# Residual stack of dynamic depthwise and sign-binarized dense convolutions with group normalization

A Trainium2 kernel in raw Bass, and a series of changes to it. Each change is traced through the code, then its result is given.

For each of eight samples the kernel keeps all 32 channels in `y` in SBUF and runs three depthwise layers, with one dense layer on signs between the first and the second. In a depthwise layer VectorE, TensorE and ScalarE turn group statistics into per-sample taps, `copy_predicated` spreads the taps into `w_center` and `w_halo`, and TensorE accumulates center and halo matmuls in six PSUM banks, which VectorE adds back onto `y`. The SP and GpSimd queues copy halo rows, and GpSimd corrects their borders. For the dense layer ScalarE writes FP8 signs, which travel through DRAM into a parity layout and return as FP16 sums. Every order between engines, and between dependent instructions of one engine other than TensorE, comes from explicit semaphores such as `acc_full`, `acc_free`, `spread_ready` and the `link` helpers.

## The inputs

The reference program's inputs, by name, type and shape:

~~~text
x: float32 [8, 32, 384, 384]
L0_conv_w1: float32 [32, 128]
L0_conv_b1: float32 [128]
L0_conv_w2: float32 [128, 288]
L0_conv_b2: float32 [288]
L1_conv_W: float32 [32, 32, 3, 3]
L2_conv_w1: float32 [32, 128]
L2_conv_b1: float32 [128]
L2_conv_w2: float32 [128, 288]
L2_conv_b2: float32 [288]
L3_conv_w1: float32 [32, 128]
L3_conv_b1: float32 [128]
L3_conv_w2: float32 [128, 288]
L3_conv_b2: float32 [288]
~~~

## The kernel

This version passes the check below.

~~~python
from contextlib import ExitStack
import numpy as np
import concourse.bass as bass
from concourse import mybir
from concourse.alu_op_type import AluOpType as ALU
ACT = mybir.ActivationFunctionType
AX = mybir.AxisListType
F32 = mybir.dt.float32
F16 = mybir.dt.float16
F8 = mybir.dt.float8e4
U8 = mybir.dt.uint8
B, C, H, W = 8, 32, 384, 384
HID = 128
TAPS = 9
S = 16
R = 8
CH = 1
P = S * CH * R
HV = C // CH
G = H // R
WS = W // S
N = G * WS
THIRDS = 3
KN = N // THIRDS
LAYERS = 4
DENSE = 1
DEPTHWISE = [0, 2, 3]
ND = len(DEPTHWISE)
GN_EPS = 1e-5
PAIRS = C // 2
BATCH_PAIRS = 2
BATCHES = PAIRS // BATCH_PAIRS
BATCH_CH = 2 * BATCH_PAIRS
HALO_SLOTS = 3
W_CHUNKS = 2
TOP, BOTTOM, LEFT, RIGHT, CORNERS, ONES_ROW = 0, 16, 32, 40, 48, 52
HALF = P // 2
SP_COPIES = 8
POOL_COPIES = 8
SUBS = 32
WINDOWS = 6
WROWS = G // WINDOWS
WN = WROWS * WS
PITCH = WS + 1
PLANE = (WROWS + 2) * PITCH
STAGED = (G + 2) * PITCH
GROUPS = 4
D_SLOTS = 3
D_HALVES = 2
D_CH = C // D_HALVES
A_HALO = 0
A_W = A_HALO + HALO_SLOTS * BATCH_PAIRS * N * 4
A_JUNK = A_W + W_CHUNKS * (BATCH_CH + BATCH_PAIRS) * P * 4
A_STAGE = A_JUNK + N * 2
A_END = A_STAGE + 2 * (BATCH_CH * STAGED + 4)
SIGN_BYTES = SUBS * PLANE + 64
A_SIGN = 0
A_DSTAGE = A_SIGN + 2 * SIGN_BYTES
A_D = A_DSTAGE + SUBS * WN * 2
A_DENSE_END = A_D + D_SLOTS * D_CH * WN * 2
ARENA = max(A_END, A_DENSE_END)
STAGE_BYTES = BATCH_CH * STAGED + 4
C_ONES = 0
C_SEL = C_ONES + P
C_OUTSIDE = C_SEL + ND * P
C_INSIDE = C_OUTSIDE + 4
C_DENSE = C_INSIDE + 4
C_KEPT = C_DENSE + 16 * TAPS
C_MASKS = C_KEPT
M_TY, M_TX = 3 * R, 3 * P
MASKS = 2 * (M_TY + M_TX) + 1
C_ALL = C_MASKS + MASKS
def places():
    p = np.arange(P)
    center = [(q % R, q // R) for q in p]
    halo = {}
    for base in (0, HALF):
        for j in range(S):
            halo[base + TOP + j] = (-1, j)
            halo[base + BOTTOM + j] = (R, j)
        for i in range(R):
            halo[base + LEFT + i] = (i, -1)
            halo[base + RIGHT + i] = (i, S)
        for n, at in enumerate(((-1, -1), (-1, S), (R, -1), (R, S))):
            halo[base + CORNERS + n] = at
    return center, halo
def shape_constants():
    center, halo = places()
    cst = np.zeros((P, C_ALL), np.float32)
    cst[:, C_ONES:C_ONES + P] = 1.0 / (2 * P)
    for n in range(ND):
        cst[n, C_SEL + n * P:C_SEL + (n + 1) * P] = 1.0
    def taps_masks(at, place, first):
        ty = cst[:, first:first + M_TY].reshape(P, 3, R)
        tx = cst[:, first + M_TY:first + M_TY + M_TX].reshape(P, 3, S, R)
        y, x = place
        for t in range(3):
            for i in range(R):
                ty[at, t, i] = y - i == t - 1
            for j in range(S):
                tx[at, t, j, :] = x - j == t - 1
        cst[:, first:first + M_TY] = ty.reshape(P, -1)
        cst[:, first + M_TY:first + M_TY + M_TX] = tx.reshape(P, -1)
    for p in range(P):
        taps_masks(p, center[p], C_MASKS)
    second = C_MASKS + M_TY + M_TX
    for p, place in halo.items():
        taps_masks(p, place, second)
    for base in (0, HALF):
        at = base + ONES_ROW
        cst[at, second:second + R] = 1.0
        cst[at, second + M_TY:second + M_TY + P] = 1.0
        cst[at, C_MASKS + MASKS - 1] = 1.0
    outside = np.zeros((P, 4), np.float32)
    for p, (y, x) in halo.items():
        outside[p] = [y < 0, y >= R, x < 0, x >= S]
    cst[:, C_OUTSIDE:C_OUTSIDE + 4] = outside
    cst[:, C_INSIDE:C_INSIDE + 4] = 1.0 - outside
    dense = np.zeros((P, 2, 2, 4, 3, 3), np.float32)
    for q in range(P):
        a, b = q // 64, q // 32 % 2
        for a_out in range(2):
            for b_out in range(2):
                for kind in range(4):
                    di = (1 if a_out else -1) if kind in (1, 3) else 0
                    dj = (1 if b_out else -1) if kind in (2, 3) else 0
                    dy, dx = 2 * di + a - a_out, 2 * dj + b - b_out
                    if abs(dy) <= 1 and abs(dx) <= 1:
                        dense[q, a_out, b_out, kind, dy + 1, dx + 1] = 1.0
    cst[:, C_DENSE:C_KEPT] = dense.reshape(P, -1)
    return cst
def act_channels(s, li):
    if li == 0:
        return [c for c in range(C) if c % BATCH_CH < 2] if s == 0 else list(range(C - 2))
    return list(range(C - 1)) if li == 2 else []
def dve_channels(s, li):
    return [c for c in range(C) if c not in act_channels(s, li)]
def stat_count(channels, s, li):
    return sum(len(channels(t, m)) for t in range(s + 1) for m in range(ND) if (t, m) <= (s, li))
def conv_preact_kernel(nc, x, w1, b1, w2, b2, w_dense, consts, out):
    ctx = ExitStack()
    with ctx:
        def sb(name, shape, dt):
            return ctx.enter_context(nc.sbuf_tensor(name, shape, dt))
        def sem(name):
            return ctx.enter_context(nc.semaphore(name))
        y = sb("y", [P, HV, N], F32)
        arena = sb("arena", [P, ARENA // 4], F32)
        cst = sb("cst", [P, C_KEPT], F32)
        masks = sb("masks", [P, MASKS], U8)
        w1_sb = sb("w1_sb", [HID, ND, C], F32)
        w2_sb = sb("w2_sb", [HID, ND, C * TAPS], F32)
        b1_sb = sb("b1_sb", [HID, ND], F32)
        b2_sb = sb("b2_sb", [P, C * TAPS], F32)
        wd_center = sb("wd_center", [P, P], F8)
        wd_side = sb("wd_side", [P, 2, 2, 3, 32], F8)
        mean = sb("mean", [P, C], F32)
        nvar = sb("nvar", [P, C], F32)
        gmean = sb("gmean", [P, C], F32)
        dev = sb("dev", [P, C], F32)
        spread = sb("spread", [P, C], F32)
        var = sb("var", [P, C], F32)
        std = sb("std", [P, C], F32)
        rstd = sb("rstd", [P, C], F32)
        newton = sb("newton", [P, C], F32)
        pooled = sb("pooled", [P, C], F32)
        fill = sb("fill", [P, 4, PAIRS], F32)
        hid_sum = sb("hid_sum", [HID, 1], F32)
        hidden = sb("hidden", [HID, P], F32)
        taps = sb("taps", [P, C, TAPS], F32)
        halo_taps = sb("halo_taps", [P, PAIRS, TAPS], F32)
        tap_sum = sb("tap_sum", [P, PAIRS], F32)
        shift = sb("shift", [P, PAIRS], F32)
        dense_stats = sb("dense_stats", [P, C, WINDOWS, 6], F32)
        sum0 = sb("sum0", [P, C], F32)
        neg_mean = sb("neg_mean", [P, PAIRS], F32)
        acc = ctx.enter_context(nc.psum_tensor("acc", [P, 8, 512], F32))
        signs = nc.dram_tensor("signs", [P, C, STAGED], F8, kind="Internal").ap()
        dense_out = nc.dram_tensor("dense_out", [WINDOWS, P, C, WN], F16, kind="Internal").ap()
        def part(start, size, dt):
            return arena[:, start // 4:(start + size) // 4].bitcast(dt)
        halo = arena[:, A_HALO // 4:A_W // 4].rearrange("p (k q n) -> p k q n", k=HALO_SLOTS, q=BATCH_PAIRS)
        w_all = arena[:, A_W // 4:A_JUNK // 4]
        w_center = w_all[:, 0:W_CHUNKS * BATCH_CH * P].rearrange("p (k c m) -> p k c m", k=W_CHUNKS, c=BATCH_CH)
        w_halo = w_all[:, W_CHUNKS * BATCH_CH * P:].rearrange("p (k q m) -> p k q m", k=W_CHUNKS, q=BATCH_PAIRS)
        junk = part(A_JUNK, 2 * N, F8).rearrange("p (k n) -> p k n", k=2)
        stage_bytes = part(A_STAGE, 2 * STAGE_BYTES, F8)
        stage = [stage_bytes[:, k * STAGE_BYTES:k * STAGE_BYTES + BATCH_CH * STAGED]
                 .rearrange("p (c g w) -> p c g w", c=BATCH_CH, w=PITCH) for k in range(2)]
        sign_in = [part(A_SIGN + k * SIGN_BYTES, SIGN_BYTES, F8) for k in range(2)]
        d_stage = part(A_DSTAGE, SUBS * WN * 2, F16).rearrange("p (u n) -> p u n", u=SUBS)
        d_in = part(A_D, D_SLOTS * D_CH * WN * 2, F16).rearrange("p (k c n) -> p k c n", k=D_SLOTS, c=D_CH)
        raw = dense_stats[:].rearrange("p c w s -> p (c w s)")[:, 0:C * TAPS]
        raw_masks = arena[:, A_STAGE // 4:A_STAGE // 4 + MASKS]
        ones = cst[:, C_ONES:C_ONES + P]
        ps_gmean = acc[:, 6, 0:C]
        ps_half = acc[:, 6, C:2 * C]
        ps_var = acc[:, 5, 0:C]
        ps_sign = acc[:, 6, 3 * C:3 * C + PAIRS]
        ps_taps = acc[:, 7, 0:C * TAPS]
        spread_c = acc[:, 7, C * TAPS:C * TAPS + BATCH_CH * 3 * R].rearrange("p (c x i) -> p c x i", x=3, i=R)
        spread_h = acc[:, 7, C * TAPS + BATCH_CH * 3 * R:C * TAPS + (BATCH_CH + BATCH_PAIRS) * 3 * R]\
            .rearrange("p (q x i) -> p q x i", x=3, i=R)
        params_in = sem("params_in")
        dense_in = sem("dense_in")
        cleared = sem("cleared")
        masks_ready = sem("masks_ready")
        setup_done = sem("setup_done")
        loaded = [sem(f"loaded{b}") for b in range(BATCHES)]
        stored = [sem(f"stored{b}") for b in range(BATCHES)]
        act_stat = sem("act_stat")
        dve_stat = sem("dve_stat")
        means_ready = sem("means_ready")
        spread_ready = sem("spread_ready")
        group_var_ready = sem("group_var_ready")
        var_ready = sem("var_ready")
        std_ready = sem("std_ready")
        fill_ready = sem("fill_ready")
        hidden_ready = sem("hidden_ready")
        taps_ready = sem("taps_ready")
        center_ready = sem("center_ready")
        halo_w_ready = sem("halo_w_ready")
        acc_full = [sem(f"acc_full{k}") for k in range(THIRDS)]
        acc_free = [sem(f"acc_free{k}") for k in range(THIRDS)]
        halo_sides = [sem(f"halo_sides{k}") for k in range(HALO_SLOTS)]
        halo_corners = [sem(f"halo_corners{k}") for k in range(HALO_SLOTS)]
        border_done = sem("border_done")
        ring_ready = sem("ring_ready")
        stage_clean = sem("stage_clean")
        sum0_ready = sem("sum0_ready")
        neg_sum_ready = sem("neg_sum_ready")
        neg_seen = sem("neg_seen")
        sign_ready = sem("sign_ready")
        sign_out = [sem(f"sign_out{k}") for k in range(2)]
        sign_loaded = [sem(f"sign_loaded{k}") for k in range(2)]
        dense_full = sem("dense_full")
        dense_seen = sem("dense_seen")
        d_written = [sem(f"d_written{k}") for k in range(2)]
        d_loaded = [sem(f"d_loaded{k}") for k in range(D_SLOTS)]
        d_added = sem("d_added")
        d_added_last = sem("d_added_last")
        dve_link = sem("dve_link")
        act_link = sem("act_link")
        pool_link = sem("pool_link")
        LINEAR = [(TOP, S, 7, R, -WS), (BOTTOM, S, 0, R, WS), (LEFT, R, (S - 1) * R, 1, -1), (RIGHT, R, 0, 1, 1)]
        CORNER = [(CORNERS, 1, P - 1, 1, -WS - 1), (CORNERS + 1, 1, R - 1, 1, -WS + 1),
                  (CORNERS + 2, 1, (S - 1) * R, 1, WS - 1), (CORNERS + 3, 1, 0, 1, WS + 1)]
        def copy_halo(eng, kinds, bt, done):
            slot, first = bt % HALO_SLOTS, bt % BATCHES * BATCH_CH
            for row, n, source, step, move in kinds:
                size = N - abs(move)
                d0, s0 = max(-move, 0), max(move, 0)
                for odd in range(2):
                    at = odd * HALF + row
                    eng.dma_start(
                        halo[at:at + n, slot, :, d0:d0 + size],
                        y[source:source + (n - 1) * step + 1:step, first + odd:first + odd + 3:2, s0:s0 + size])\
                        .then_inc(done[slot], 16)
        def wait_halo_source(eng, bt):
            d, b = bt // BATCHES, bt % BATCHES
            s, li = d // ND, d % ND
            if bt >= HALO_SLOTS:
                eng.wait_ge(acc_full[THIRDS - 1], 2 * BATCH_PAIRS * (bt - HALO_SLOTS + 1))
            if li == 0:
                eng.wait_ge(loaded[b], 16 * (s + 1))
            elif li == 1:
                eng.wait_ge(d_added, (s + 1) * (WINDOWS * D_HALVES - 1))
                eng.wait_ge(d_added_last, s + 1)
                eng.wait_ge(ring_ready, s + 1)
            else:
                eng.wait_ge(acc_free[THIRDS - 1], (d - 1) * PAIRS + (b + 1) * BATCH_PAIRS)
        block = ctx.enter_context(nc.Block())
        @block.sync
        def _(sp):
            def load(s, b):
                at = slice(b * BATCH_CH, (b + 1) * BATCH_CH)
                sp.dma_start(y[:, at, :].rearrange("p c n -> p (c n)"),
                             x[s, :, at].rearrange("p c g w -> p (c g w)")).then_inc(loaded[b], 16)
            def store(s, b):
                at = slice(b * BATCH_CH, (b + 1) * BATCH_CH)
                sp.wait_ge(acc_free[THIRDS - 1], ((s * ND + ND - 1) * BATCHES + b + 1) * BATCH_PAIRS)
                sp.dma_start(out[s, :, at].rearrange("p c g w -> p (c g w)"),
                             y[:, at, :].rearrange("p c n -> p (c n)")).then_inc(stored[b], 16)
            def halos(bt):
                wait_halo_source(sp, bt)
                copy_halo(sp, LINEAR, bt, halo_sides)
            def write_signs(s, b):
                sp.wait_ge(sign_ready, s * PAIRS + (b + 1) * BATCH_PAIRS)
                src = stage_bytes[:, (b % 2) * STAGE_BYTES:(b % 2) * STAGE_BYTES + BATCH_CH * STAGED]
                for i in range(R):
                    to = (i % 2) * 64 + (i // 2) * S
                    sp.dma_start(signs[to:to + S, b * BATCH_CH:(b + 1) * BATCH_CH, :].rearrange("p c n -> p (c n)"),
                                 src[i:i + (S - 1) * R + 1:R, :]).then_inc(sign_out[b % 2], 16)
            def load_signs(s, w):
                done = s * WINDOWS + w
                if w >= 2:
                    sp.wait_ge(dense_full, 4 * GROUPS * (done - 1))
                for a in range(2):
                    for b in range(2):
                        q, p2 = 64 * a + 32 * b, 64 * a + b
                        sp.dma_start(
                            sign_in[w % 2][q:q + 32, 0:SUBS * PLANE].rearrange("p (u n) -> p u n", u=SUBS),
                            signs[p2:p2 + 63:2, :, w * WROWS * PITCH:w * WROWS * PITCH + PLANE]
                            .rearrange("u c n -> c u n")).then_inc(sign_loaded[w % 2], 16)
            def load_dense(s, w):
                for k in range(2):
                    sp.wait_ge(d_written[k], 64 * (s * WINDOWS + w + 1))
                for half in range(D_HALVES):
                    n = w * D_HALVES + half
                    if n >= D_SLOTS:
                        sp.wait_ge(d_added, s * (WINDOWS * D_HALVES - 1) + n - D_SLOTS + 1)
                    for i in range(R):
                        p2 = (i % 2) * 64 + (i // 2) * S
                        sp.dma_start(
                            d_in[i:i + (S - 1) * R + 1:R, n % D_SLOTS].rearrange("p c n -> p (c n)"),
                            dense_out[w, p2:p2 + S, half * D_CH:(half + 1) * D_CH, :].rearrange("p c n -> p (c n)"))\
                            .then_inc(d_loaded[n % D_SLOTS], 16)
            for b in range(BATCHES):
                load(0, b)
            sp.wait_ge(cleared, 3)
            for bt in range(HALO_SLOTS):
                halos(bt)
            for s in range(B):
                first = s * ND * BATCHES
                for b in range(BATCHES):
                    if b + HALO_SLOTS < BATCHES:
                        halos(first + b + HALO_SLOTS)
                    if b > 0:
                        write_signs(s, b - 1)
                write_signs(s, BATCHES - 1)
                sp.wait_ge(acc_full[THIRDS - 1], 2 * (s * ND + 1) * PAIRS)
                for k in range(2):
                    sp.wait_ge(sign_out[k], 16 * R * (BATCHES // 2) * (s + 1))
                load_signs(s, 0)
                load_signs(s, 1)
                for w in range(WINDOWS):
                    if w + 2 < WINDOWS:
                        load_signs(s, w + 2)
                    load_dense(s, w)
                first += BATCHES
                for b in range(HALO_SLOTS):
                    halos(first + b)
                for b in range(BATCHES):
                    halos(first + b + HALO_SLOTS)
                first += BATCHES
                for b in range(BATCHES):
                    store(s, b)
                    if s < B - 1:
                        if b > 0:
                            sp.wait_ge(stored[b - 1], 16 * (s + 1))
                            load(s + 1, b - 1)
                        if b == BATCHES - 1:
                            sp.wait_ge(stored[b], 16 * (s + 1))
                            load(s + 1, b)
                    if b + HALO_SLOTS < BATCHES or s < B - 1:
                        halos(first + b + HALO_SLOTS)
            for b in range(BATCHES):
                sp.wait_ge(stored[b], 16 * B)
        @block.gpsimd
        def _(pool):
            nc.gpsimd.memset(arena[:, A_HALO // 4:A_W // 4], 1.0).then_inc(cleared, 1)
            nc.gpsimd.memset(arena[:, A_W // 4:A_JUNK // 4], 0.0).then_inc(cleared, 1)
            nc.gpsimd.memset(b2_sb[:], 0.0).then_inc(cleared, 1)
            pool.wait_ge(cleared, 3)
            pool.wait_ge(masks_ready, 1)
            nc.gpsimd.memset(arena[:, A_STAGE // 4:(A_STAGE + 2 * STAGE_BYTES) // 4], 0.0).then_inc(stage_clean, 1)
            links = [0]
            def corners(bt):
                wait_halo_source(pool, bt)
                copy_halo(pool, CORNER, bt, halo_corners)
            def border(bt):
                d, b = bt // BATCHES, bt % BATCHES
                slot, turn = bt % HALO_SLOTS, bt // HALO_SLOTS + 1
                pool.wait_ge(fill_ready, d + 1)
                pool.wait_ge(halo_sides[slot], 16 * SP_COPIES * turn)
                pool.wait_ge(halo_corners[slot], 16 * POOL_COPIES * turn)
                for kinds in ((0, 1), (2, 3)):
                    for q in range(BATCH_PAIRS):
                        of = halo[:, slot, q]
                        by_patch = of.rearrange("p (g w) -> p g w", w=WS)
                        strips = (of[:, 0:WS], of[:, N - WS:N], by_patch[:, :, 0], by_patch[:, :, WS - 1])
                        for kind in kinds:
                            pair = b * BATCH_PAIRS + q
                            fix = nc.gpsimd.tensor_scalar(
                                strips[kind], strips[kind], cst[:, C_INSIDE + kind:C_INSIDE + kind + 1],
                                fill[:, kind, pair:pair + 1], ALU.mult, ALU.add)
                    if kinds[0] == 0:
                        fix.then_inc(pool_link, 1)
                        links[0] += 1
                        pool.wait_ge(pool_link, links[0])
                fix.then_inc(border_done, 1)
            for bt in range(HALO_SLOTS):
                corners(bt)
            for s in range(B):
                for li in range(ND):
                    first = (s * ND + li) * BATCHES
                    if li == 1:
                        for n in range(WINDOWS * D_HALVES - 1):
                            w, half = n // D_HALVES, n % D_HALVES
                            uses = s * (WINDOWS * D_HALVES // D_SLOTS) + n // D_SLOTS + 1
                            pool.wait_ge(d_loaded[n % D_SLOTS], 16 * R * uses)
                            at = y[:, half * D_CH:(half + 1) * D_CH, w * WN:(w + 1) * WN]
                            nc.gpsimd.tensor_tensor(at, d_in[:, n % D_SLOTS], at, ALU.add).then_inc(d_added, 1)
                        for b in range(HALO_SLOTS):
                            corners(first + b)
                    if li == 1 or s == 0 and li == 0:
                        border(first)
                        border(first + 1)
                    else:
                        border(first + 1)
                    if li == 2 and s < B - 1:
                        nc.gpsimd.memset(arena[:, A_STAGE // 4:(A_STAGE + 2 * STAGE_BYTES) // 4], 0.0)\
                            .then_inc(stage_clean, 1)
                    follows = li == 1 or li == 2 and s < B - 1
                    for b in range(BATCHES):
                        if b + HALO_SLOTS < BATCHES or follows:
                            corners(first + b + HALO_SLOTS)
                        if b + 2 < BATCHES or b + 2 == BATCHES and follows:
                            border(first + b + 2)
        @block.scalar
        def _(act):
            act.dma_start(cst[:], consts[:, 0:C_KEPT]).then_inc(params_in, 16)
            act.dma_start(raw_masks, consts[:, C_MASKS:C_ALL]).then_inc(params_in, 16)
            with nc.allow_non_contiguous_dma(reason="once, 16 KB each"):
                for n in range(ND):
                    act.dma_start(w1_sb[:, n, :], w1[n].rearrange("c m -> m c")).then_inc(params_in, 16)
                    act.dma_start(w2_sb[:, n, :], w2[n]).then_inc(params_in, 16)
                    act.dma_start(b1_sb[:, n:n + 1], b1[n].rearrange("(m a) -> m a", a=1)).then_inc(params_in, 16)
            for q in range(4):
                act.dma_start(raw[q * C:(q + 1) * C, :], w_dense).then_inc(dense_in, 16)
            act.wait_ge(cleared, 3)
            for n in range(ND):
                act.dma_start(b2_sb[n:n + 1, :], b2[n].rearrange("(a m) -> a m", a=1)).then_inc(params_in, 16)
            links = [0]
            def link(ins):
                ins.then_inc(act_link, 1)
                links[0] += 1
                act.wait_ge(act_link, links[0])
            def channel_stats(c):
                link(nc.scalar.activation(junk[:, 0], y[:, c, :], ACT.Identity, scale=1.0 / N,
                                          accum_out=mean[:, c:c + 1], saturate=False))
                nc.scalar.activation(junk[:, 1], y[:, c, :], ACT.Square, bias=mean[:, c:c + 1], scale=-1.0,
                                     accum_out=nvar[:, c:c + 1], saturate=False).then_inc(act_stat, 1)
            def x_stats(s):
                for c in act_channels(s, 0):
                    act.wait_ge(loaded[c // BATCH_CH], 16 * (s + 1))
                    channel_stats(c)
            def root(d):
                act.wait_ge(var_ready, d + 1)
                nc.scalar.activation(std[:], var[:], ACT.Sqrt).then_inc(std_ready, 1)
            def pair_sum(s, g):
                act.wait_ge(acc_free[THIRDS - 1], s * ND * PAIRS + g + 1)
                for c in (2 * g, 2 * g + 1):
                    last = nc.scalar.activation(junk[:, c % 2], y[:, c, :], ACT.Identity, scale=1.0 / N,
                                                accum_out=sum0[:, c:c + 1], saturate=False)
                last.then_inc(sum0_ready, 1)
                if g == 0:
                    act.wait_ge(sum0_ready, s * PAIRS + 1)
            def pair_signs(s, g):
                act.wait_ge(neg_sum_ready, s * PAIRS + g + 1)
                nc.scalar.activation(neg_mean[:, g:g + 1], ps_sign[:, g:g + 1], ACT.Copy, scale=-1.0)\
                    .then_inc(neg_seen, 1)
                act.wait_ge(neg_seen, s * PAIRS + g + 1)
                b = g // BATCH_PAIRS
                if g % BATCH_PAIRS == 0:
                    act.wait_ge(stage_clean, s + 1)
                    if s * BATCHES + b >= 2:
                        act.wait_ge(sign_out[b % 2], 16 * R * ((s * BATCHES + b) // 2))
                for c in range(2):
                    to = stage[b % 2][:, g % BATCH_PAIRS * 2 + c, 1:1 + G, 0:WS]
                    last = nc.scalar.activation(to, y[:, 2 * g + c, :].rearrange("p (g w) -> p g w", w=WS),
                                                ACT.Sign, bias=neg_mean[:, g:g + 1], saturate=False)
                last.then_inc(sign_ready, 1)
            def dense(s):
                for w in range(WINDOWS):
                    for bi in range(GROUPS):
                        n = (s * WINDOWS + w) * GROUPS + bi
                        half = bi // 2
                        if bi % 2 == 0:
                            act.wait_ge(d_written[half], 64 * (s * WINDOWS + w))
                        for part_ in range(2):
                            act.wait_ge(dense_full, 4 * n + 2 * (part_ + 1))
                            bank = 4 * (n % 2) + 2 * part_
                            to = d_stage[:, bi * 8 + part_ * 4:bi * 8 + part_ * 4 + 4, :]
                            nc.scalar.activation(to.rearrange("p u n -> p (u n)"), acc[:, bank:bank + 2, 0:KN],
                                                 ACT.Copy).then_inc(dense_seen, 1)
                        if bi % 2 == 1:
                            act.wait_ge(dense_seen, 2 * (n + 1))
                            for a in range(2):
                                for b in range(2):
                                    q, p2 = 64 * a + 32 * b, 64 * a + b + 32 * half
                                    act.dma_start(
                                        dense_out[w, p2:p2 + 31:2].rearrange("u c n -> c u n"),
                                        d_stage[q:q + 32, half * 16:(half + 1) * 16, :]).then_inc(d_written[half], 16)
                for k in range(2):
                    act.wait_ge(d_written[k], 64 * WINDOWS * (s + 1))
                act.wait_ge(dense_seen, 2 * GROUPS * WINDOWS * (s + 1))
                nc.scalar.activation(arena[:, A_HALO // 4:A_W // 4],
                                     cst[:, 0:1].to_broadcast([P, (A_W - A_HALO) // 4]),
                                     ACT.Identity, scale=float(2 * P)).then_inc(ring_ready, 1)
            act.wait_ge(params_in, 16 * (2 + 4 * ND))
            x_stats(0)
            for s in range(B):
                d = s * ND
                root(d)
                for g in range(PAIRS):
                    pair_sum(s, g)
                    if g > 0:
                        pair_signs(s, g - 1)
                pair_signs(s, PAIRS - 1)
                dense(s)
                root(d + 1)
                for c in act_channels(s, 2):
                    act.wait_ge(acc_free[THIRDS - 1], (d + 1) * PAIRS + c // 2 + 1)
                    channel_stats(c)
                root(d + 2)
                if s < B - 1:
                    x_stats(s + 1)
        @block.vector
        def _(dve):
            links = [0]
            def link(ins):
                ins.then_inc(dve_link, 1)
                links[0] += 1
                dve.wait_ge(dve_link, links[0])
            term = dense_stats[:].rearrange("p c w s -> p (c w s)")[:, C * TAPS:2 * C * TAPS]
            raw3 = raw.rearrange("p (o t) -> p o t", t=TAPS)
            term3 = term.rearrange("p (o t) -> p o t", t=TAPS)
            dve.wait_ge(params_in, 16 * (2 + 4 * ND))
            nc.vector.tensor_copy(masks[:], raw_masks).then_inc(masks_ready, 1)
            nc.vector.memset(acc[:, 7, :], 0.0)
            dve.wait_ge(dense_in, 16 * 4)
            link(nc.vector.tensor_scalar(term, raw, 0.0, None, ALU.is_lt))
            link(nc.vector.scalar_tensor_tensor(raw, raw, 0.0, term, ALU.is_gt, ALU.subtract))
            for a in range(2):
                for b in range(2):
                    for kind in range(4):
                        n = C_DENSE + ((a * 2 + b) * 4 + kind) * TAPS
                        link(nc.vector.tensor_tensor(term3, raw3, cst[:, n:n + TAPS].unsqueeze(1)
                                                     .to_broadcast([P, C, TAPS]), ALU.mult))
                        at = (2 * a + b) * C
                        to = wd_center[:, at:at + C] if kind == 0 else wd_side[:, a, b, kind - 1, :]
                        link(nc.vector.tensor_reduce(spread[:], term3, AX.X, ALU.add))
                        link(nc.vector.tensor_copy(to, spread[:], saturate=False))
            dve.sem_inc(setup_done, 2)
            mask = {"c": (masks[:, 0:M_TY], masks[:, M_TY:M_TY + M_TX]),
                    "h": (masks[:, M_TY + M_TX:2 * M_TY + M_TX], masks[:, 2 * M_TY + M_TX:2 * (M_TY + M_TX)])}
            shift_mask = masks[:, MASKS - 1:MASKS]
            def by_row(of, src, to, n):
                for ty in range(3):
                    if ty > 0:
                        link(ins)
                    ins = nc.vector.copy_predicated(
                        to, mask[of][0][:, ty * R:(ty + 1) * R].unsqueeze(1).unsqueeze(1).to_broadcast([P, n, 3, R]),
                        src[:, :, 3 * ty:3 * ty + 3].unsqueeze(3).to_broadcast([P, n, 3, R]))
                return ins
            def by_column(of, src, to, n):
                for tx in range(3):
                    if tx > 0:
                        link(ins)
                    ins = nc.vector.copy_predicated(
                        to.rearrange("p c (j i) -> p c j i", i=R),
                        mask[of][1][:, tx * P:(tx + 1) * P].rearrange("p (j i) -> p j i", i=R).unsqueeze(1)
                        .to_broadcast([P, n, S, R]),
                        src[:, :, tx, :].unsqueeze(2).to_broadcast([P, n, S, R]))
                return ins
            def center_weights(chunk, parts=1):
                slot = chunk % W_CHUNKS
                link(by_row("c", taps[:, chunk * BATCH_CH:(chunk + 1) * BATCH_CH, :], spread_c, BATCH_CH))
                step = BATCH_CH // parts
                for c in range(0, BATCH_CH, step):
                    by_column("c", spread_c[:, c:c + step], w_center[:, slot, c:c + step], step)\
                        .then_inc(center_ready, BATCH_PAIRS // parts)
            def halo_weights(chunk):
                slot = chunk % W_CHUNKS
                link(by_row("h", halo_taps[:, chunk * BATCH_PAIRS:(chunk + 1) * BATCH_PAIRS, :], spread_h, BATCH_PAIRS))
                by_column("h", spread_h, w_halo[:, slot], BATCH_PAIRS).then_inc(halo_w_ready, BATCH_PAIRS)
            def channel_stats(c):
                parts = dense_stats[:, 0, 0:THIRDS, :]
                for k in range(THIRDS):
                    last = nc.vector.bn_stats(parts[:, k, :], y[:, c, k * KN:(k + 1) * KN])
                link(last)
                both = dense_stats[:, 0, THIRDS, 0:2]
                link(nc.vector.bn_aggr(both, parts.rearrange("p k s -> p (k s)")))
                nc.vector.tensor_copy(mean[:, c:c + 1], both[:, 0:1])
                link(nc.vector.tensor_scalar(nvar[:, c:c + 1], both[:, 1:2], float(N), None, ALU.mult))
                dve.sem_inc(dve_stat, 1)
            def head(d):
                li = d % ND
                dve.wait_ge(means_ready, d + 1)
                link(nc.vector.tensor_tensor(dev[:], mean[:], ps_gmean, ALU.subtract))
                link(nc.vector.scalar_tensor_tensor(spread[:], dev[:], float(N), dev[:], ALU.mult, ALU.mult))
                nc.vector.tensor_tensor(spread[:], spread[:], nvar[:], ALU.add).then_inc(spread_ready, 1)
                link(nc.vector.tensor_copy(gmean[:], ps_gmean))
                link(nc.vector.scalar_tensor_tensor(pooled[:], ps_half, 2.0, gmean[:], ALU.mult, ALU.subtract))
                nc.vector.tensor_tensor(fill[:], cst[:, C_OUTSIDE:C_OUTSIDE + 4].unsqueeze(2).to_broadcast([P, 4, PAIRS]),
                                        gmean[:, 0:C:2].unsqueeze(1).to_broadcast([P, 4, PAIRS]), ALU.mult)\
                    .then_inc(fill_ready, 1)
                if li == 1:
                    nc.vector.memset(w_all, 0.0)
                dve.wait_ge(group_var_ready, d + 1)
                nc.vector.tensor_scalar(var[:], ps_var, 1.0 / N, GN_EPS, ALU.mult, ALU.add).then_inc(var_ready, 1)
                dve.wait_ge(std_ready, d + 1)
                link(nc.vector.reciprocal(rstd[:], std[:]))
                link(nc.vector.scalar_tensor_tensor(newton[:], rstd[:], -0.5, rstd[:], ALU.mult, ALU.mult))
                link(nc.vector.tensor_tensor(newton[:], newton[:], var[:], ALU.mult))
                link(nc.vector.scalar_tensor_tensor(rstd[:], newton[:], 1.5, rstd[:], ALU.add, ALU.mult))
                link(nc.vector.tensor_tensor(pooled[:], pooled[:], rstd[:], ALU.mult))
                link(nc.vector.scalar_tensor_tensor(newton[:], w1_sb[:, li, :], 1.0, pooled[:], ALU.mult, ALU.mult,
                                                    accum_out=hid_sum[:]))
                nc.vector.tensor_scalar(hidden[:], hid_sum[:].to_broadcast([HID, P]), b1_sb[:, li:li + 1], 0.0,
                                        ALU.add, ALU.max).then_inc(hidden_ready, 1)
                dve.wait_ge(taps_ready, d + 1)
                by_tap = ps_taps.rearrange("p (c t) -> p c t", t=TAPS)
                link(nc.vector.tensor_tensor(taps[:, 0:BATCH_CH], by_tap[:, 0:BATCH_CH],
                                             rstd[:, 0:BATCH_CH].unsqueeze(2).to_broadcast([P, BATCH_CH, TAPS]),
                                             ALU.mult))
                center_weights(0, BATCH_PAIRS)
                for odd in range(2):
                    at = slice(odd * HALF, (odd + 1) * HALF)
                    ins = nc.vector.tensor_tensor(
                        halo_taps[at], by_tap[at, odd:C:2, :],
                        rstd[at, odd:C:2].unsqueeze(2).to_broadcast([HALF, PAIRS, TAPS]), ALU.mult)
                link(ins)
                link(nc.vector.tensor_reduce(tap_sum[:], halo_taps[:], AX.X, ALU.add))
                link(nc.vector.scalar_tensor_tensor(shift[:], tap_sum[:], -1.0, gmean[:, 0:C:2], ALU.mult, ALU.mult))
                link(nc.vector.copy_predicated(
                    halo_taps[:], shift_mask.unsqueeze(2).to_broadcast([P, PAIRS, TAPS]),
                    shift[:].unsqueeze(2).to_broadcast([P, PAIRS, TAPS])))
                halo_weights(0)
                nc.vector.tensor_tensor(taps[:, BATCH_CH:], by_tap[:, BATCH_CH:],
                                        rstd[:, BATCH_CH:].unsqueeze(2).to_broadcast([P, C - BATCH_CH, TAPS]),
                                        ALU.mult).then_inc(dve_link, 1)
                links[0] += 1
                dve.wait_ge(dve_link, links[0])
            def evict(n, g):
                for k in range(THIRDS):
                    dve.wait_ge(acc_full[k], 2 * (n + 1))
                    at = y[:, 2 * g:2 * g + 2, k * KN:(k + 1) * KN]
                    nc.vector.tensor_tensor(at, acc[:, 2 * k:2 * k + 2, 0:KN], at, ALU.add).then_inc(acc_free[k], 1)
            def depthwise(d):
                head(d)
                for g in range(PAIRS):
                    evict(d * PAIRS + g, g)
                    chunk = g // BATCH_PAIRS + 1
                    if chunk < BATCHES:
                        if g % BATCH_PAIRS == 0:
                            center_weights(chunk)
                        else:
                            halo_weights(chunk)
            def window_stats(w, half):
                for c in range(half * D_CH, (half + 1) * D_CH):
                    last = nc.vector.bn_stats(dense_stats[:, c, w, :], y[:, c, w * WN:(w + 1) * WN])
                return last
            def dense(s):
                adds = WINDOWS * D_HALVES - 1
                for w in range(WINDOWS - 1):
                    for half in range(D_HALVES):
                        dve.wait_ge(d_added, s * adds + w * D_HALVES + half + 1)
                        window_stats(w, half)
                w, n = WINDOWS - 1, WINDOWS * D_HALVES - 1
                dve.wait_ge(d_loaded[n % D_SLOTS], 16 * R * (s + 1) * (WINDOWS * D_HALVES // D_SLOTS))
                nc.vector.memset(acc[:, 7, C * TAPS:C * TAPS + (BATCH_CH + BATCH_PAIRS) * 3 * R], 0.0)
                at = y[:, D_CH:C, w * WN:(w + 1) * WN]
                nc.vector.tensor_tensor(at, d_in[:, n % D_SLOTS], at, ALU.add).then_inc(d_added_last, 1)
                dve.wait_ge(d_added_last, s + 1)
                window_stats(w, 1)
                dve.wait_ge(d_added, (s + 1) * adds)
                link(window_stats(w, 0))
                of = dense_stats[:].rearrange("p c w (e k) -> p c (w e) k", k=3)
                means, spreads = of[:, :, :, 1], of[:, :, :, 2]
                link(nc.vector.tensor_reduce(mean[:], means, AX.X, ALU.add))
                link(nc.vector.tensor_scalar(mean[:], mean[:], 1.0 / (2 * WINDOWS), None, ALU.mult))
                link(nc.vector.tensor_tensor(means, means, mean[:].unsqueeze(2).to_broadcast([P, C, 2 * WINDOWS]),
                                             ALU.subtract))
                link(nc.vector.scalar_tensor_tensor(means, means, float(WN // 2), means, ALU.mult, ALU.mult))
                link(nc.vector.tensor_tensor(spreads, spreads, means, ALU.add))
                link(nc.vector.tensor_reduce(nvar[:], spreads, AX.X, ALU.add))
                dve.sem_inc(dve_stat, C)
            for c in dve_channels(0, 0):
                dve.wait_ge(loaded[c // BATCH_CH], 16)
                channel_stats(c)
            for s in range(B):
                for li in range(ND):
                    if li == 1:
                        dense(s)
                    depthwise(s * ND + li)
                    if li == 1:
                        for c in dve_channels(s, 2):
                            dve.wait_ge(acc_free[THIRDS - 1], (s * ND + li + 1) * PAIRS)
                            channel_stats(c)
                if s < B - 1:
                    for c in dve_channels(s + 1, 0):
                        dve.wait_ge(loaded[c // BATCH_CH], 16 * (s + 2))
                        channel_stats(c)
        @block.tensor
        def _(pe):
            pe.wait_ge(setup_done, 2)
            def both(src):
                pairs = src[:].rearrange("p (g e) -> p g e", e=2)
                return [pairs[:, :, e].unsqueeze(2).to_broadcast([P, PAIRS, 2]) for e in range(2)]
            def group_sums(to, src):
                for e, cols in enumerate(both(src)):
                    last = nc.tensor.matmul(to, ones, cols, start=e == 0, stop=e == 1)
                return last
            def head(d):
                s, li = d // ND, d % ND
                pe.wait_ge(act_stat, stat_count(act_channels, s, li))
                pe.wait_ge(dve_stat, stat_count(dve_channels, s, li))
                group_sums(ps_gmean, mean)
                nc.tensor.matmul(ps_half, ones, mean[:], start=True, stop=True).then_inc(means_ready, 1)
                pe.wait_ge(spread_ready, d + 1)
                group_sums(ps_var, spread).then_inc(group_var_ready, 1)
                nc.tensor.matmul(ps_taps, cst[:, C_SEL + li * P:C_SEL + (li + 1) * P], b2_sb[:], start=True, stop=False)
                pe.wait_ge(hidden_ready, d + 1)
                nc.tensor.matmul(ps_taps, hidden[:], w2_sb[:, li, :], start=False, stop=True).then_inc(taps_ready, 1)
            def sign_mean(s, g):
                pe.wait_ge(sum0_ready, s * PAIRS + g + 1)
                if g > 0:
                    pe.wait_ge(neg_seen, s * PAIRS + g)
                for e in range(2):
                    last = nc.tensor.matmul(ps_sign[:, g:g + 1], ones, sum0[:, 2 * g + e:2 * g + e + 1],
                                            start=e == 0, stop=e == 1)
                last.then_inc(neg_sum_ready, 1)
            def depthwise(d):
                head(d)
                for g in range(PAIRS):
                    n, chunk = d * PAIRS + g, g // BATCH_PAIRS
                    slot, q = chunk % W_CHUNKS, g % BATCH_PAIRS
                    bt = d * BATCHES + chunk
                    if d % ND == 0 and g > 1:
                        sign_mean(d // ND, g - 2)
                    pe.wait_ge(center_ready, n + 1)
                    for k in range(THIRDS):
                        if n > 0:
                            pe.wait_ge(acc_free[k], n)
                        for odd in range(2):
                            nc.tensor.matmul(acc[:, 2 * k + odd, 0:KN], w_center[:, slot, 2 * q + odd, :],
                                             y[:, 2 * g + odd, k * KN:(k + 1) * KN], start=True, stop=False)
                    pe.wait_ge(halo_w_ready, n + 1)
                    pe.wait_ge(border_done, bt + 1)
                    for k in range(THIRDS):
                        for odd in range(2):
                            at = slice(odd * HALF, (odd + 1) * HALF)
                            nc.tensor.matmul(acc[:, 2 * k + odd, 0:KN], w_halo[at, slot, q, :],
                                             halo[at, bt % HALO_SLOTS, q, k * KN:(k + 1) * KN],
                                             start=False, stop=True).then_inc(acc_full[k], 1)
                if d % ND == 0:
                    for g in (PAIRS - 2, PAIRS - 1):
                        sign_mean(d // ND, g)
            def source(w, bi, bj, count, di, dj):
                row, col = bi + di, bj + dj
                up, left = row // GROUPS, col // 8
                at = ((row % GROUPS) * 8 + col % 8) * PLANE + (1 + up) * PITCH + left
                planes = sign_in[w % 2][:, at:at + count * PLANE].rearrange("p (u n) -> p u n", u=count)
                return planes[:, :, 0:WROWS * PITCH].rearrange("p u (g w) -> p u g w", w=PITCH)[:, :, :, 0:WS]
            def dense(s):
                for k in range(THIRDS):
                    pe.wait_ge(acc_free[k], (s * ND + 1) * PAIRS)
                pe.wait_ge(neg_seen, (s + 1) * PAIRS)
                for w in range(WINDOWS):
                    pe.wait_ge(sign_loaded[w % 2], 64 * (s * (WINDOWS // 2) + w // 2 + 1))
                    for bi in range(GROUPS):
                        n = (s * WINDOWS + w) * GROUPS + bi
                        if n >= 2:
                            pe.wait_ge(dense_seen, 2 * (n - 1))
                        first = 4 * (n % 2)
                        for t in range(4):
                            for kind in range(3):
                                for a in range(2):
                                    for b in range(2):
                                        di = (1 if a else -1) if kind != 1 else 0
                                        dj = (1 if b else -1) if kind != 0 else 0
                                        at = slice(64 * a + 32 * b, 64 * a + 32 * b + 32)
                                        split = t == 0 and dj < 0 or t == 3 and dj > 0
                                        for u in range(2) if split else (0,):
                                            count = 1 if split else 2
                                            nc.tensor.matmul(
                                                acc[at, first + t, u * WN:(u + count) * WN], wd_side[:, a, b, kind, :],
                                                source(w, bi, 2 * t + u, count, di, dj), start=kind == 0, stop=False)
                        for t in range(4):
                            nc.tensor.matmul(acc[:, first + t, 0:KN], wd_center[:], source(w, bi, 2 * t, 2, 0, 0),
                                             start=False, stop=True).then_inc(dense_full, 1)
            for s in range(B):
                for li in range(ND):
                    if li == 1:
                        dense(s)
                    depthwise(s * ND + li)
def kernel(**inputs):
    import concourse.bacc as bacc
    from concourse.bass_utils import run_bass_kernel_spmd
    def lay(a):
        return np.ascontiguousarray(a)
    xs = np.asarray(inputs["x"]).reshape(B, HV, CH, G, R, WS, S).transpose(0, 6, 2, 4, 1, 3, 5)
    arrays = {"x": lay(xs).reshape(B, P, HV, G, WS)}
    for n, name in enumerate(("L0", "L2", "L3")):
        for part in ("w1", "b1", "w2", "b2"):
            arrays[f"{part}_{n}"] = lay(inputs[f"{name}_conv_{part}"])
    arrays["w_dense"] = lay(np.asarray(inputs["L1_conv_W"]).reshape(C, C, TAPS).transpose(1, 0, 2)).reshape(C, C * TAPS)
    arrays["consts"] = shape_constants()
    nc = bacc.Bacc("TRN2", target_bir_lowering=False, num_devices=1)
    aps = {name: nc.dram_tensor(name, a.shape, mybir.dt.from_np(a.dtype), kind="ExternalInput").ap()
           for name, a in arrays.items()}
    out = nc.dram_tensor("out", (B, P, HV, G, WS), F32, kind="ExternalOutput").ap()
    conv_preact_kernel(nc, aps["x"], *([aps[f"{part}_{n}"] for n in range(3)] for part in ("w1", "b1", "w2", "b2")),
                       aps["w_dense"], aps["consts"], out)
    r = run_bass_kernel_spmd(nc, [arrays], core_ids=[0])
    got = r.results[0]["out"].reshape(B, S, CH, R, HV, G, WS).transpose(0, 4, 2, 5, 3, 6, 1)
    return lay(got).reshape(B, C, H, W)
~~~

## The check

Each version is built for the chip and then run in the instruction-level simulator with its race detector on. The run must end, and the outputs must be finite and agree with the reference within bounds. A version can fail by a data race (a PSUM bank conflict among them), a semaphore race, a deadlock, NaN or inf, wrong values, a read of memory that it has not written, or a refusal by the build. The simulator fills memory that was never written with NaN and refuses most reads of bytes that still belong to an earlier tile.

## Change 1, to the kernel above

~~~diff
--- before.py
+++ after.py
@@ -540,24 +540,20 @@
                                                      .to_broadcast([P, C, TAPS]), ALU.mult))
                         at = (2 * a + b) * C
                         to = wd_center[:, at:at + C] if kind == 0 else wd_side[:, a, b, kind - 1, :]
-                        link(nc.vector.tensor_reduce(spread[:], term3, AX.X, ALU.add))
-                        link(nc.vector.tensor_copy(to, spread[:], saturate=False))
+                        with nc.allow_low_precision(reason="one term of each sum is not zero"):
+                            link(nc.vector.tensor_reduce(to, term3, AX.X, ALU.add))
             dve.sem_inc(setup_done, 2)
             mask = {"c": (masks[:, 0:M_TY], masks[:, M_TY:M_TY + M_TX]),
                     "h": (masks[:, M_TY + M_TX:2 * M_TY + M_TX], masks[:, 2 * M_TY + M_TX:2 * (M_TY + M_TX)])}
             shift_mask = masks[:, MASKS - 1:MASKS]
             def by_row(of, src, to, n):
                 for ty in range(3):
-                    if ty > 0:
-                        link(ins)
                     ins = nc.vector.copy_predicated(
                         to, mask[of][0][:, ty * R:(ty + 1) * R].unsqueeze(1).unsqueeze(1).to_broadcast([P, n, 3, R]),
                         src[:, :, 3 * ty:3 * ty + 3].unsqueeze(3).to_broadcast([P, n, 3, R]))
                 return ins
             def by_column(of, src, to, n):
                 for tx in range(3):
-                    if tx > 0:
-                        link(ins)
                     ins = nc.vector.copy_predicated(
                         to.rearrange("p c (j i) -> p c j i", i=R),
                         mask[of][1][:, tx * P:(tx + 1) * P].rearrange("p (j i) -> p j i", i=R).unsqueeze(1)
~~~

The change reduces `term3` straight into the FP8 weights `wd_center` and `wd_side`, and drops the `link` between successive `copy_predicated` instructions in `by_row` and `by_column`. Two things are to be checked: whether the three predicated writes to one destination stay correctly ordered without a semaphore wait, and whether each sum written by `tensor_reduce` is exact in FP8.

`by_row` issues three `copy_predicated` instructions with the same `to`. In `center_weights(0, BATCH_PAIRS)`, the first user in `head(0)`, `to` is `spread_c`, 4 × 3 × 8 = 96 columns of bank 7. The masks pick different elements for each `ty`, but every copy names all 96 columns as its output. The copy with `ty` = 0 stands behind the `link` on `taps`. Between it and the copy with `ty` = 1 there is no wait; the remaining `link` around `by_row` follows the third copy.

Program order does not fill the gap: the Trainium skill's VectorE page calls the drain between Vector instructions a gap between starts, not a fence on data. The second write to `spread_c` is unordered with the first, a data race. `by_column` has the same fault on `w_center`, but runs after `by_row`.

`raw` holds −1, 0 or 1, and the `dense` array sets at most one of nine taps per row, output parity and kind. Each FP8 sum is therefore exactly −1, 0 or 1, and its `link` precedes `setup_done`.

Verdict: it fails with a data race.

Result: the version failed with a data race.

~~~text
RaceCondition: Single-core race (core 0)
WRITE(acc) without proper synchronization with prior op WRITE(acc) which is DVE instruction #148, but this WRITE is only synchronized with DVE instructions through #147.
Prior Instruction I-13435 : DVE CopyPredicated wait:S[dve_link]>=93 out=[dt.float32@acc_set+3872:[[4096, 128], [1, 96]]] in=[dt.uint8@masks_set:[[817, 128], [0, 4], [0, 3], [1, 8]], dt.float32@taps_set:[[288, 128], [9, 4], [1, 3], [0, 8]]] 
Current Instruction I-13436 : DVE CopyPredicated out=[dt.float32@acc_set+3872:[[4096, 128], [1, 96]]] in=[dt.uint8@masks_set+8:[[817, 128], [0, 4], [0, 3], [1, 8]], dt.float32@taps_set+3:[[288, 128], [9, 4], [1, 3], [0, 8]]] 
~~~

## Change 2, to the kernel above

~~~diff
--- before.py
+++ after.py
@@ -731,12 +731,16 @@
                     if d % ND == 0 and g > 1:
                         sign_mean(d // ND, g - 2)
                     pe.wait_ge(center_ready, n + 1)
-                    for k in range(THIRDS):
-                        if n > 0:
-                            pe.wait_ge(acc_free[k], n)
-                        for odd in range(2):
-                            nc.tensor.matmul(acc[:, 2 * k + odd, 0:KN], w_center[:, slot, 2 * q + odd, :],
-                                             y[:, 2 * g + odd, k * KN:(k + 1) * KN], start=True, stop=False)
+                    for turn in range(2):
+                        for k in range(THIRDS):
+                            if turn == 0 and n > 0:
+                                pe.wait_ge(acc_free[k], n)
+                            for half in range(2):
+                                odd = half ^ turn
+                                at = slice(half * HALF, (half + 1) * HALF)
+                                nc.tensor.matmul(acc[:, 2 * k + odd, 0:KN], w_center[at, slot, 2 * q + odd, :],
+                                                 y[at, 2 * g + odd, k * KN:(k + 1) * KN],
+                                                 start=turn == 0, stop=False)
                     pe.wait_ge(halo_w_ready, n + 1)
                     pe.wait_ge(border_done, bt + 1)
                     for k in range(THIRDS):
~~~

The change splits each full-height center matmul into two matmuls over 64 partitions, issued in two turns that swap the halves between the two banks of each third. Two things are to be checked: whether matmuls from different row halves into one bank of `acc`, the `w_halo` ones included, never overlap in time, and whether `start=turn == 0` opens each bank's sum exactly once.

In turn 0, `odd = half ^ turn` equals `half`: rows 0–63 write bank `2 * k` and rows 64–127 write bank `2 * k + 1`. In turn 1 the halves swap, so at `k` = 0 rows 0–63 write bank 1, which rows 64–127 wrote in turn 0. The four matmuls of `k` = 1 and 2 stand between them, but the loop's only wait is under `turn == 0`, so turn 1 waits for nothing.

Issue order is not enough. The Trainium skill's PSUM page says that different row tiles may not access one bank at the same time and that software must synchronise them. At `n` = 0 the first matmul of turn 1 meets an unordered write to bank 1. The `w_halo` matmuls repeat the fault later: rows 0–63 enter bank 0 after rows 64–127 of turn 1, behind `halo_w_ready` and `border_done`, which no matmul increments.

`start=turn == 0` gives each of the six banks one opening matmul over 128 partitions, and all later ones accumulate. The flags are right, but they order nothing.

Verdict: it fails with a data race.

Result: the version failed with a data race.

~~~text
PsumBankConflict: PSUM bank conflict (core 0): PE WRITE(acc) and the earlier PE WRITE(acc) both use PSUM bank 1, partitions 0-31, and nothing orders them: the earlier instruction is PE instruction #9 and engine PE is only synchronized with PE instructions through #7. PSUM collision: two Tensor Engine matmuls from different row tiles (stationary operands at SBUF partitions 64 and 0, tiling mode 64x128) write the same PSUM bank quadrant (partitions 0-127 and 0-127) without ordering. The PE array runs different row tiles of one tiling mode concurrently; on trn2 this is NRT error 1004 (PSUM_COLLISION) at 4 or more fp32 columns per matmul and silently wrong sums at 1-2 columns. Order the two with a semaphore wait, or put them on different banks. (neuron-cc's scheduler fences such pairs, in a pass concourse does not run; Tile serializes the accesses to each PSUM bank.)
[cut]
~~~

## Change 3, to the kernel above

~~~diff
--- before.py
+++ after.py
@@ -287,10 +287,10 @@
             def write_signs(s, b):
                 sp.wait_ge(sign_ready, s * PAIRS + (b + 1) * BATCH_PAIRS)
                 src = stage_bytes[:, (b % 2) * STAGE_BYTES:(b % 2) * STAGE_BYTES + BATCH_CH * STAGED]
-                for i in range(R):
-                    to = (i % 2) * 64 + (i // 2) * S
-                    sp.dma_start(signs[to:to + S, b * BATCH_CH:(b + 1) * BATCH_CH, :].rearrange("p c n -> p (c n)"),
-                                 src[i:i + (S - 1) * R + 1:R, :]).then_inc(sign_out[b % 2], 16)
+                for a in range(2):
+                    to = signs[a * 64:(a + 1) * 64, b * BATCH_CH:(b + 1) * BATCH_CH, :]
+                    sp.dma_start(to.rearrange("(i j) c n -> j i (c n)", j=S), src[a:P:2, :])\
+                        .then_inc(sign_out[b % 2], 16)
             def load_signs(s, w):
                 done = s * WINDOWS + w
                 if w >= 2:
@@ -309,12 +309,10 @@
                     n = w * D_HALVES + half
                     if n >= D_SLOTS:
                         sp.wait_ge(d_added, s * (WINDOWS * D_HALVES - 1) + n - D_SLOTS + 1)
-                    for i in range(R):
-                        p2 = (i % 2) * 64 + (i // 2) * S
-                        sp.dma_start(
-                            d_in[i:i + (S - 1) * R + 1:R, n % D_SLOTS].rearrange("p c n -> p (c n)"),
-                            dense_out[w, p2:p2 + S, half * D_CH:(half + 1) * D_CH, :].rearrange("p c n -> p (c n)"))\
-                            .then_inc(d_loaded[n % D_SLOTS], 16)
+                    for a in range(2):
+                        src = dense_out[w, a * 64:(a + 1) * 64, half * D_CH:(half + 1) * D_CH, :]
+                        sp.dma_start(d_in[a:P:2, n % D_SLOTS].rearrange("p c n -> p (c n)"),
+                                     src.rearrange("(i j) c n -> j i (c n)", j=S)).then_inc(d_loaded[n % D_SLOTS], 16)
             for b in range(BATCHES):
                 load(0, b)
             sp.wait_ge(cleared, 3)
@@ -330,7 +328,7 @@
                 write_signs(s, BATCHES - 1)
                 sp.wait_ge(acc_full[THIRDS - 1], 2 * (s * ND + 1) * PAIRS)
                 for k in range(2):
-                    sp.wait_ge(sign_out[k], 16 * R * (BATCHES // 2) * (s + 1))
+                    sp.wait_ge(sign_out[k], 16 * 2 * (BATCHES // 2) * (s + 1))
                 load_signs(s, 0)
                 load_signs(s, 1)
                 for w in range(WINDOWS):
@@ -398,7 +396,7 @@
                         for n in range(WINDOWS * D_HALVES - 1):
                             w, half = n // D_HALVES, n % D_HALVES
                             uses = s * (WINDOWS * D_HALVES // D_SLOTS) + n // D_SLOTS + 1
-                            pool.wait_ge(d_loaded[n % D_SLOTS], 16 * R * uses)
+                            pool.wait_ge(d_loaded[n % D_SLOTS], 16 * 2 * uses)
                             at = y[:, half * D_CH:(half + 1) * D_CH, w * WN:(w + 1) * WN]
                             nc.gpsimd.tensor_tensor(at, d_in[:, n % D_SLOTS], at, ALU.add).then_inc(d_added, 1)
                         for b in range(HALO_SLOTS):
@@ -465,7 +463,7 @@
                 if g % BATCH_PAIRS == 0:
                     act.wait_ge(stage_clean, s + 1)
                     if s * BATCHES + b >= 2:
-                        act.wait_ge(sign_out[b % 2], 16 * R * ((s * BATCHES + b) // 2))
+                        act.wait_ge(sign_out[b % 2], 16 * 2 * ((s * BATCHES + b) // 2))
                 for c in range(2):
                     to = stage[b % 2][:, g % BATCH_PAIRS * 2 + c, 1:1 + G, 0:WS]
                     last = nc.scalar.activation(to, y[:, 2 * g + c, :].rearrange("p (g w) -> p g w", w=WS),
@@ -659,7 +657,7 @@
                         dve.wait_ge(d_added, s * adds + w * D_HALVES + half + 1)
                         window_stats(w, half)
                 w, n = WINDOWS - 1, WINDOWS * D_HALVES - 1
-                dve.wait_ge(d_loaded[n % D_SLOTS], 16 * R * (s + 1) * (WINDOWS * D_HALVES // D_SLOTS))
+                dve.wait_ge(d_loaded[n % D_SLOTS], 16 * 2 * (s + 1) * (WINDOWS * D_HALVES // D_SLOTS))
                 nc.vector.memset(acc[:, 7, C * TAPS:C * TAPS + (BATCH_CH + BATCH_PAIRS) * 3 * R], 0.0)
                 at = y[:, D_CH:C, w * WN:(w + 1) * WN]
                 nc.vector.tensor_tensor(at, d_in[:, n % D_SLOTS], at, ALU.add).then_inc(d_added_last, 1)
~~~

The change replaces the eight DMAs per transfer in `write_signs` and `load_dense` with two, each covering every second partition, and rescales the semaphore waits. Two things are to be checked: whether both sides of each merged `dma_start` have compatible shapes and the same `j`, `i` element order, and whether every wait on `sign_out` and `d_loaded` matches two DMAs per transfer.

`src[a:P:2, :]` has 64 partitions of 4 × 1250 = 5000 elements, and the DRAM side is `j i (c n)`, 16 × 4 × 5000. Both hold 64 rows, walked with `j` outside `i`. Row 4j + i of the SBUF side is partition a + 8j + 2i; the DRAM side puts it in row 64a + 16i + j. The replaced loop sent partition i' + 8j to row `(i % 2) * 64 + (i // 2) * S` + j, the same place with i' = a + 2i. `load_dense` uses the same map backwards, with rows of 16 × 192 = 3072. Only dim 0 of each SBUF side steps partitions; the rows are reshaped on the DRAM side.

Each transfer now increments by 2 × 16 = 32. `sign_out` has four transfers per slot and sample: SP waits for 128 × (s + 1), and ScalarE for 32 per earlier use of the stage slot. `d_loaded` also has four per slot and sample: GpSimd waits for 32 × `uses`, and VectorE, at `n` = 11, for 32 × 4 × (s + 1). These four waits are all there are, and each asks for the full count.

Verdict: it passes the check.

Result: the version passed the check.

## Change 4, to the kernel above

~~~diff
--- before.py
+++ after.py
@@ -195,7 +195,7 @@
         ones = cst[:, C_ONES:C_ONES + P]
         ps_gmean = acc[:, 6, 0:C]
         ps_half = acc[:, 6, C:2 * C]
-        ps_var = acc[:, 5, 0:C]
+        ps_var = acc[:, 6, 2 * C:3 * C]
         ps_sign = acc[:, 6, 3 * C:3 * C + PAIRS]
         ps_taps = acc[:, 7, 0:C * TAPS]
         spread_c = acc[:, 7, C * TAPS:C * TAPS + BATCH_CH * 3 * R].rearrange("p (c x i) -> p c x i", x=3, i=R)
@@ -540,24 +540,20 @@
                                                      .to_broadcast([P, C, TAPS]), ALU.mult))
                         at = (2 * a + b) * C
                         to = wd_center[:, at:at + C] if kind == 0 else wd_side[:, a, b, kind - 1, :]
-                        link(nc.vector.tensor_reduce(spread[:], term3, AX.X, ALU.add))
-                        link(nc.vector.tensor_copy(to, spread[:], saturate=False))
+                        with nc.allow_low_precision(reason="one term of each sum is not zero"):
+                            link(nc.vector.tensor_reduce(to, term3, AX.X, ALU.add))
             dve.sem_inc(setup_done, 2)
             mask = {"c": (masks[:, 0:M_TY], masks[:, M_TY:M_TY + M_TX]),
                     "h": (masks[:, M_TY + M_TX:2 * M_TY + M_TX], masks[:, 2 * M_TY + M_TX:2 * (M_TY + M_TX)])}
             shift_mask = masks[:, MASKS - 1:MASKS]
             def by_row(of, src, to, n):
                 for ty in range(3):
-                    if ty > 0:
-                        link(ins)
                     ins = nc.vector.copy_predicated(
                         to, mask[of][0][:, ty * R:(ty + 1) * R].unsqueeze(1).unsqueeze(1).to_broadcast([P, n, 3, R]),
                         src[:, :, 3 * ty:3 * ty + 3].unsqueeze(3).to_broadcast([P, n, 3, R]))
                 return ins
             def by_column(of, src, to, n):
                 for tx in range(3):
-                    if tx > 0:
-                        link(ins)
                     ins = nc.vector.copy_predicated(
                         to.rearrange("p c (j i) -> p c j i", i=R),
                         mask[of][1][:, tx * P:(tx + 1) * P].rearrange("p (j i) -> p j i", i=R).unsqueeze(1)
@@ -598,6 +594,7 @@
                     .then_inc(fill_ready, 1)
                 if li == 1:
                     nc.vector.memset(w_all, 0.0)
+                    nc.vector.memset(acc[:, 7, C * TAPS:C * TAPS + (BATCH_CH + BATCH_PAIRS) * 3 * R], 0.0)
                 dve.wait_ge(group_var_ready, d + 1)
                 nc.vector.tensor_scalar(var[:], ps_var, 1.0 / N, GN_EPS, ALU.mult, ALU.add).then_inc(var_ready, 1)
                 dve.wait_ge(std_ready, d + 1)
@@ -660,7 +657,6 @@
                         window_stats(w, half)
                 w, n = WINDOWS - 1, WINDOWS * D_HALVES - 1
                 dve.wait_ge(d_loaded[n % D_SLOTS], 16 * R * (s + 1) * (WINDOWS * D_HALVES // D_SLOTS))
-                nc.vector.memset(acc[:, 7, C * TAPS:C * TAPS + (BATCH_CH + BATCH_PAIRS) * 3 * R], 0.0)
                 at = y[:, D_CH:C, w * WN:(w + 1) * WN]
                 nc.vector.tensor_tensor(at, d_in[:, n % D_SLOTS], at, ALU.add).then_inc(d_added_last, 1)
                 dve.wait_ge(d_added_last, s + 1)
~~~

The change moves `ps_var` to bank 6, moves a bank 7 memset into `head`, reduces directly into FP8 weights, and drops links in `by_row` and `by_column`. Two things are to be checked: whether the matmuls into `ps_var` and `ps_taps` are kept apart from vector accesses to banks 6 and 7, and whether successive `copy_predicated` writes stay ordered without `link`.

In VectorE's `head`, the add into `spread` increments `spread_ready`. The next instruction, `link(nc.vector.tensor_copy(gmean[:], ps_gmean))`, reads columns 0–31 of bank 6. After its `ps_half` matmul TensorE waits only for `pe.wait_ge(spread_ready, d + 1)` before `group_sums(ps_var, spread)`, and `ps_var` is now columns 64–95 of that bank. Nothing orders the matmul after the copy. The columns are disjoint, but the Trainium skill's PSUM page counts any two engines in one bank and quadrant as a collision, and both span all 128 partitions. The conflict stands at `d` = 0.

Bank 7 holds a second one. The moved memset, under `li == 1`, follows `spread_ready` and precedes the wait on `group_var_ready`, while TensorE issues its first `ps_taps` matmul with no further wait. That needs `d` = 1, so it comes later.

`by_row` now issues three copies into `spread_c` with no wait between them, so they are unordered too. They start only after `taps_ready`, which TensorE increments after the `ps_var` matmuls, so bank 6 breaks first.

Verdict: it fails with a data race.

Result: the version failed with a data race.

~~~text
PsumBankConflict: PSUM bank conflict (core 0): PE WRITE(acc) and the earlier DVE READ(acc) both use PSUM bank 6, partitions 0-31, and nothing orders them: the earlier instruction is DVE instruction #136 and engine PE is only synchronized with DVE instructions through #135. Two engines may not access one 2048-byte PSUM bank within the same 32-partition quadrant at the same time, reads included and whether or not their bytes overlap (here partitions 0-127 on DVE and 0-127 on PE): the bank is one single-ported RAM per partition and the hardware does not arbitrate. On trn2 the NEFF runs to completion and NRT reports TRAINIUM_NC_ERROR_TYPE_PSUM_COLLISION (NRT_EXEC_COMPLETED_WITH_ERR, code 1004), a colliding read can return corrupted data and a colliding Activation or DVE write is mostly dropped; measured for every pairing of a PE write, an Activation read or write and a DVE read or write in one block, clean across quadrants and across banks. Order the two with a semaphore wait, or put them on different banks. (neuron-cc's scheduler fences such pairs, in a pass concourse does not run; Tile serializes the accesses to each PSUM bank.)
[cut]
~~~

## Change 5, to the kernel above

~~~diff
--- before.py
+++ after.py
@@ -221,6 +221,7 @@
         center_ready = sem("center_ready")
         halo_w_ready = sem("halo_w_ready")
         acc_full = [sem(f"acc_full{k}") for k in range(THIRDS)]
+        half_added = [sem(f"half_added{k}") for k in range(THIRDS)]
         acc_free = [sem(f"acc_free{k}") for k in range(THIRDS)]
         halo_sides = [sem(f"halo_sides{k}") for k in range(HALO_SLOTS)]
         halo_corners = [sem(f"halo_corners{k}") for k in range(HALO_SLOTS)]
@@ -731,15 +732,22 @@
                     if d % ND == 0 and g > 1:
                         sign_mean(d // ND, g - 2)
                     pe.wait_ge(center_ready, n + 1)
-                    for k in range(THIRDS):
-                        if n > 0:
-                            pe.wait_ge(acc_free[k], n)
-                        for odd in range(2):
-                            nc.tensor.matmul(acc[:, 2 * k + odd, 0:KN], w_center[:, slot, 2 * q + odd, :],
-                                             y[:, 2 * g + odd, k * KN:(k + 1) * KN], start=True, stop=False)
+                    for turn in range(2):
+                        for k in range(THIRDS):
+                            if turn == 1:
+                                pe.wait_ge(half_added[k], 4 * n + 2)
+                            elif n > 0:
+                                pe.wait_ge(acc_free[k], n)
+                            for half in range(2):
+                                odd = half ^ turn
+                                at = slice(half * HALF, (half + 1) * HALF)
+                                nc.tensor.matmul(acc[:, 2 * k + odd, 0:KN], w_center[at, slot, 2 * q + odd, :],
+                                                 y[at, 2 * g + odd, k * KN:(k + 1) * KN],
+                                                 start=turn == 0, stop=False).then_inc(half_added[k], 1)
                     pe.wait_ge(halo_w_ready, n + 1)
                     pe.wait_ge(border_done, bt + 1)
                     for k in range(THIRDS):
+                        pe.wait_ge(half_added[k], 4 * n + 4)
                         for odd in range(2):
                             at = slice(odd * HALF, (odd + 1) * HALF)
                             nc.tensor.matmul(acc[:, 2 * k + odd, 0:KN], w_halo[at, slot, q, :],
~~~

The change splits each center matmul into two partition halves issued in two turns, and adds `half_added` semaphores awaited before the second turn and before the halo matmuls. Two things are to be checked: whether the thresholds `4 * n + 2` and `4 * n + 4` separate all matmuls of different row halves in one bank, and whether `start=turn == 0` opens each bank's sum exactly once.

Each pair `n` issues four center matmuls per third, and each increments `half_added[k]`: 4n before the pair, 4n + 2 after turn 0, 4n + 4 after turn 1. No later matmul on that semaphore is issued before its wait, so each threshold is met only when every matmul it counts has completed. Bank `2 * k` takes rows 0–63, then 64–127, then halo rows 0–63; bank `2 * k + 1` takes 64–127, then 0–63, then halo 64–127. The waits for 4n + 2 and 4n + 4 stand at both changes of rows, and the two matmuls of one turn use different banks. The next pair opens behind `acc_free[k]`, which VectorE increments after `acc_full[k]` has counted both halo matmuls. Every wait on `half_added` is on matmuls issued earlier, so none can block itself.

In turn 0, half 0 opens banks 0, 2 and 4, and half 1 opens banks 1, 3 and 5. Each opening writes 128 partitions, so all four quadrants are cleared once. Turn 1 and the halo matmuls have `start` false and add to the same channel's sum.

Verdict: it passes the check.

Result: the version passed the check.
